# A change to a kernel

A Trainium2 kernel in raw Bass. Each change is traced through the code before it is run; then its result is given, and at the end why.

## The inputs

From the reference program:

~~~python
kernel_name = 'mk_flamingo_gated_d2_seqx_r2_d0c4ad'
~~~

The reference program's inputs, by name, type and shape:

~~~text
x: float32 [4, 1024, 1024]
ctx_2048: float32 [4, 1024, 1024]
g_xattn: float32 [2]
g_ffn: float32 [2]
L0_ffn_weight: float32 [1024, 1024]
L0_ffn_norm_weight: float32 [1024]
L1_ffn_router_w: float32 [1024, 8]
L1_ffn_Wa: float32 [8, 1024, 128]
L1_ffn_Wb: float32 [8, 128, 1024]
~~~

## The kernel

This version passes the check below. Parts that the changes do not touch are left out, as marked.

~~~python
from contextlib import ExitStack
import concourse.bass as bass
from concourse import mybir
P = 128
B, S, D = 4, 1024, 1024
TILES = B * S // P
PER_BATCH = S // P
KB = D // P
HALF = 512
E, RANK = 8, 128
HEAD_ROWS = 128
FP8_MAX, ACT_EPS, W_EPS = 448.0, 1e-4, 1e-6
# ... lines 13 to 18 left out
ROUND_INT = 1.5 * 2.0 ** 23
# ... lines 20 to 27 left out
AX = mybir.AxisListType
RMAX = bass.bass_isa.ReduceOp.max
RADD = bass.bass_isa.ReduceOp.add
ds = bass.ds
class Signal:
    def __init__(self, sem, per):
        self.sem, self.per = sem, per
    def at(self, tile, k=None, shift=0):
        return tile * self.per + (self.per * shift + (self.per if k is None else k))
def flamingo_two_layers(nc, x, ctx_in, g_xattn, g_ffn, w0, gamma, router_w, wa, wb, out):
    x_rows = x.rearrange("b s d -> (b s) d")
    c_rows = ctx_in.rearrange("b s d -> (b s) d")
    o_rows = out.rearrange("b s d -> (b s) d")
    x1_rows = nc.dram_tensor("x1_scratch", (B * S, D), F32, kind="Internal").ap()
    def rows(t, tile):
        return t[ds(tile * P, P), :]
    with ExitStack() as stack:
        def sb(name, shape, dt=F32):
            return stack.enter_context(nc.sbuf_tensor(name, shape, dt))
        def signal(name, per=1):
            return Signal(stack.enter_context(nc.semaphore(name)), per)
        tern = sb("tern", [P, KB, D], F16)
        wa_hi, wa_lo = sb("wa_hi", [P, KB, D], F16), sb("wa_lo", [P, KB, D], F16)
        wb_hi, wb_lo = sb("wb_hi", [P, E, D], F16), sb("wb_lo", [P, E, D], F16)
        arena = [sb(f"arena{i}", [P, KB * D], F16) for i in range(4)]
        slot = [sb(f"slot{i}", [P, D]) for i in range(13)]
# ... lines 54 to 56 left out
        rw_raw = sb("rw_raw", [P, KB, E])
        rw_hl = sb("rw_hl", [P, KB, 2 * E], F16)
        gate_in, gate = sb("gate_in", [P, 4]), sb("gate", [P, 4])
        neg_half, neg_one = sb("neg_half", [P, 1]), sb("neg_one", [P, 1])
        head_tab = sb("head_tab", [P, TILES, 4])
        row_tab = sb("row_tab", [P, TILES, 2])
        row_max = sb("row_max", [P, TILES])
        def lo_hi(t):
            v = t[:].bitcast(F16)
# ... lines 66 to 75 stand in the diff
        Q2, Q2T = lo_hi(slot[7])
        QHL = (lo_hi(slot[8]), lo_hi(slot[9]))
        T4HL, T4T = lo_hi(slot[10]), lo_hi(slot[11])
        PT = [a[:].rearrange("p (h j m) -> p h j m", h=2, j=KB) for a in arena[0:2]]
# ... lines 80 to 85 left out
        xam, xsafe, xrec, xk, xd, xt1, xt2, xdh, xdl = (small(f"xs{i}", KB) for i in range(9))
        cam, cab, csafe, crec, crk, cdq, ct1, ct2, cdh, cdl = (small(f"cs{i}", KB) for i in range(10))
        cham, crh, crow = small("cham"), small("crh"), small("crow", 4)
        est, emv, ea_, ec2, eab = small("est", 12), small("emv", 2), small("ea_"), small("ec2"), small("eab")
        wst, wfin, wtot = small("wst", 3 * KB), small("wfin", 4), small("wtot", 4)
        wsc, winv, wam, winvs, wamp, wab, ocol, rcol = (
            small("wsc"), small("winv"), small("wam", 3), small("winvs", 3), small("wamp", 3), small("wab"),
# ... lines 93 to 106 left out
        tp_hl = (tp16[:, 0:D], tp16[:, D:2 * D])
        turned = acc[:, 0, :].bitcast(F16)
        def blocks(ap):
            return ap.rearrange("p (k n) -> p k n", k=ap.shape[1] // P)
        def spread(ap, n=P):
            return ap.unsqueeze(2).to_broadcast([P, ap.shape[1], n])
        const_in, ids, gates, rw_in = signal("const_in", 16), signal("ids"), signal("gates"), signal("rw_in", 16)
        c_in, c_amax, c_red, c_safe, c_d = (signal("c_in", 16), signal("c_amax"), signal("c_red"), signal("c_safe"),
                                            signal("c_d", 3))
        c_rk, c_p, c_tab, c_dh = signal("c_rk"), signal("c_p", 8), signal("c_tab"), signal("c_dh")
        c_v, c_e, c_u, c_q, c_t, c_ev = (signal("c_v"), signal("c_e", 2), signal("c_u"), signal("c_q"), signal("c_t"),
                                         signal("c_ev"))
# ... lines 119 to 129 stand in the diff
        g_dve, g_pool = signal("g_dve"), signal("g_pool")
        xa_in, s2_y, s2_t, s2_qt, s2_mm, s2_x2 = (signal("xa_in", 16), signal("s2_y", 3), signal("s2_t"),
                                                  signal("s2_qt"), signal("s2_mm"), signal("s2_x2"))
        l3_st, l3_p, l3_t, l3_hi, l3_lo = (signal("l3_st", 3), signal("l3_p", 3), signal("l3_t"), signal("l3_hi"),
                                           signal("l3_lo"))
        kx_in, k_cur, k_hi, k_lo, k_t, k_ev = (signal("kx_in", 16), signal("k_cur"), signal("k_hi"), signal("k_lo"),
                                               signal("k_t", 2), signal("k_ev", 2))
        s_sc, s_mx, s_nb, s_exp, s_ri, s_pn = (signal("s_sc", 8), signal("s_mx", 8), signal("s_nb", 8),
                                               signal("s_exp", 8), signal("s_ri", 8), signal("s_pn", 8))
        s_pt, s_ph, s_pl, s_pv, s_x3 = (signal("s_pt", 8), signal("s_ph", 8), signal("s_pl", 8), signal("s_pv", 2),
                                        signal("s_x3", 2))
        l4_st, l4_p, l4_n, l4_t, l4_hi, l4_lo = (signal("l4_st", 3), signal("l4_p", 3), signal("l4_n", 4),
                                                 signal("l4_t"), signal("l4_hi"), signal("l4_lo"))
        m_t, m_ev, r_mm, r_d, r_exp, r_comb = (signal("m_t", 2), signal("m_ev", 2), signal("r_mm"), signal("r_d", 11),
                                               signal("r_exp"), signal("r_comb", 2))
        h_mm, h_s, h_hi, h_lo, h_t, h_ev = (signal("h_mm", 2), signal("h_s", 2), signal("h_hi", 2), signal("h_lo", 2),
                                            signal("h_t", 2), signal("h_ev", 2))
        o_mm, o_x4, o_out = signal("o_mm", 2), signal("o_x4", 2), signal("o_out", 16)
        pool_passed, dve_passed = (stack.enter_context(nc.semaphore(f"{e}_passed")) for e in ("pool", "dve"))
        block = stack.enter_context(nc.Block())
        def weight_tile(kind, r):
            if kind == 0:
                return w0[ds(r * P, P), :]
            if kind == 1:
                return wa[:, ds(r * P, P), :].rearrange("e k r -> k e r")
            return wb[ds(r, 1), :, :].rearrange("e r n -> (e r) n")
        def weight_slot(t, kind):
            return t[:].rearrange("p (e r) -> p e r", e=E) if kind == 1 else t[:]
        def run_phase1(eng, body):
            def straight(*steps):
                for j in steps:
                    body(j, j)
            def loop(start, end, unroll):
                with eng.Fori(0, (end - start) // unroll) as t:
# ... lines 164 to 171 stand in the diff
            straight(16, 17)
            loop(18, 22, 2)
            straight(22, 23, 24, 25)
            loop(26, 30, 2)
# ... lines 176 to 182 stand in the diff
            body(1, 1, False, True, True, True)
            with eng.Fori(1, TILES // 2 - 1) as t:
                body(t * 2, 0, True, True, True, True)
                body(t * 2 + 1, 1, True, True, True, True)
            body(TILES - 2, 0, True, True, True, True)
            body(TILES - 1, 1, True, True, True, False)
            body(TILES, 0, True, True, False, False)
            body(TILES + 1, 1, True, False, False, False)
        @block.sync
        def _(sp):
            sp.dma_start(gate_in[:, 0:2], g_xattn.partition_broadcast(P)).then_inc(const_in.sem, 16)
# ... lines 194 to 240 stand in the diff
            sp.wait_ge(g_dve.sem, 5)
            def load_k(n, first=False):
                if not first:
                    sp.wait_ge(k_lo.sem, k_lo.at(n, shift=-1))
                sp.dma_start(KX[:], rows(c_rows, n)).then_inc(kx_in.sem, 16)
            def load_xa(n, first=False):
                if not first:
                    sp.wait_ge(s2_x2.sem, s2_x2.at(n, shift=-1))
                sp.dma_start(XA[:], rows(x1_rows, n)).then_inc(xa_in.sem, 16)
            def store_out(n, par):
                sp.wait_ge(o_x4.sem, o_x4.at(n))
                sp.dma_start(rows(o_rows, n), X3[par]).then_inc(o_out.sem, 16)
# ... lines 253 to 264 left out
            with sp.Fori(1, TILES // 2 - 1) as t:
                body2(t * 2, 0, True, True)
                body2(t * 2 + 1, 1, True, True)
            for n in range(TILES - 2, TILES + 2):
                body2(n, n % 2, True, False)
            sp.wait_ge(o_out.sem, o_out.at(TILES - 1))
        @block.gpsimd
        def _(pool):
# ... lines 273 to 283 left out
            def split7(d, t1, t2, dh, dl, steps, n, k0, done):
# ... lines 285 to 288 left out
                pool.tensor_tensor(t2[:], t1[:], d[:], ALU.subtract).then_inc(steps.sem, 1)
                pool.wait_ge(steps.sem, steps.at(n, k0 + 2))
                pool.tensor_tensor(dh[:], t1[:], t2[:], ALU.subtract).then_inc(steps.sem, 1)
                pool.wait_ge(steps.sem, steps.at(n, k0 + 3))
                pool.tensor_tensor(dl[:], d[:], dh[:], ALU.subtract).then_inc(done.sem, 1)
            def c_block_max(n):
                pool.wait_ge(c_amax.sem, c_amax.at(n))
                pool.sem_inc(pool_passed, 1)
                pool.partition_all_reduce(cab[:], cam[:], P, RMAX).then_inc(c_red.sem, 1)
                pool.wait_ge(c_red.sem, c_red.at(n))
                pool.sem_inc(pool_passed, 1)
                pool.tensor_scalar(csafe[:], cab[:], W_EPS, None, ALU.max).then_inc(c_safe.sem, 1)
            def c_factors(n, first=False):
                pool.wait_ge(c_d.sem, c_d.at(n))
                if not first:
                    pool.wait_ge(c_ev.sem, c_ev.at(n, shift=-1))
                pool.sem_inc(pool_passed, 1)
                pool.tensor_scalar(crk[:], crec[:], FP8_MAX, None, ALU.mult).then_inc(c_rk.sem, 1)
                pool.tensor_scalar(cdq[:], csafe[:], crh[:], AMP / FP8_MAX, ALU.mult, ALU.mult).then_inc(c_p.sem, 1)
                split7(cdq, ct1, ct2, cdh, cdl, c_p, n, 1, c_dh)
                pool.tensor_scalar(crow[:, 0:1], crh[:], AMP, None, ALU.mult).then_inc(c_p.sem, 1)
                pool.tensor_scalar(crow[:, 1:2], cham[:], HEAD_ROWS ** -0.5 / (AMP * AMP), None,
                                   ALU.mult).then_inc(c_p.sem, 1)
                pool.tensor_scalar(crow[:, 2:3], cham[:], gate[:, 1:2], 1.0 / (AMP * PROB_AMP), ALU.mult,
                                   ALU.mult).then_inc(c_p.sem, 1)
                pool.tensor_scalar(crow[:, 3:4], cham[:], gate[:, 0:1], 1.0 / (AMP * AMP), ALU.mult,
                                   ALU.mult).then_inc(c_p.sem, 1)
                pool.wait_ge(c_p.sem, c_p.at(n))
                pool.tensor_copy(head_tab[:, ds(n, 1), :], crow[:].unsqueeze(1)).then_inc(c_tab.sem, 1)
            def c_round(n, first=False):
# ... lines 319 to 321 left out
                pool.tensor_tensor(CQ, CV[:], CE[:], ALU.subtract).then_inc(c_q.sem, 1)
            def x_rstd(n):
                pool.wait_ge(x_st.sem, x_st.at(n))
                pool.sem_inc(pool_passed, 1)
                pool.tensor_scalar(xa_[:], xmv[:, 1:2], LN_EPS, None, ALU.add).then_inc(x_p.sem, 1)
# ... lines 327 to 329 left out
            def x_factors(n, first=False):
                pool.wait_ge(x_am.sem, x_am.at(n, 2))
                if not first:
                    pool.wait_ge(x_hi.sem, x_hi.at(n, shift=-1))
                    pool.sem_inc(pool_passed, 1)
                    pool.wait_ge(x_lo.sem, x_lo.at(n, shift=-1))
                pool.sem_inc(pool_passed, 1)
                pool.tensor_scalar(xd[:], xsafe[:], AMP / FP8_MAX, None, ALU.mult).then_inc(x_p.sem, 1)
                split7(xd, xt1, xt2, xdh, xdl, x_p, n, 2, x_dh)
            def x_round(n):
                pool.wait_ge(x_u.sem, x_u.at(n))
                pool.tensor_tensor(XQ, XC[:], XS[:], ALU.subtract).then_inc(x_q.sem, 1)
            def e_sum(n):
                pool.wait_ge(e_tt.sem, e_tt.at(n))
                pool.wait_ge(xe_in.sem, xe_in.at(n))
                pool.tensor_tensor(XE[:], XE[:], XD[:], ALU.add).then_inc(e_add.sem, 1)
            def e_factors(n):
                pool.wait_ge(e_st.sem, e_st.at(n))
                pool.sem_inc(pool_passed, 1)
                pool.tensor_scalar(ea_[:], emv[:, 1:2], 1.0 + RMS_EPS, RMS_EPS * LN_EPS, ALU.mult,
                                   ALU.add).then_inc(e_p.sem, 1)
                pool.tensor_copy(row_tab[:, ds(n, 1), 0:1], emv[:, 0:1].unsqueeze(1)).then_inc(e_rm.sem, 1)
                pool.wait_ge(e_p.sem, e_p.at(n, 1))
                pool.tensor_tensor(ec2[:], ea_[:], neg_half[:], ALU.pow).then_inc(e_p.sem, 1)
                pool.wait_ge(e_p.sem, e_p.at(n))
                pool.tensor_copy(row_tab[:, ds(n, 1), 1:2], ec2[:].unsqueeze(1)).then_inc(e_rm.sem, 1)
            def e_row_max(n):
                pool.wait_ge(e_ab.sem, e_ab.at(n))
                pool.tensor_tensor(row_max[:, ds(n, 1)], eab[:], ec2[:], ALU.mult).then_inc(e_rm.sem, 1)
            def body(j, s):
# ... lines 360 to 378 stand in the diff
                if c_first:
                    c_round(j + 9, s == -9)
            def weight_scales():
                pool.wait_ge(wf_dve.sem, 4)
# ... lines 383 to 392 left out
                pool.tensor_scalar(wamp[:], winvs[:], AMP, None, ALU.mult).then_inc(wf_pool.sem, 1)
# ... lines 394 to 413 left out
            def ln_factors(n, st, p, mv, a, rs, nb, shift):
                pool.wait_ge(st.sem, st.at(n, shift=shift))
                pool.sem_inc(pool_passed, 1)
                pool.tensor_scalar(a[:], mv[:, 1:2], LN_EPS, 1.0 / (AMP * AMP), ALU.add, ALU.mult).then_inc(p.sem, 1)
# ... lines 418 to 422 left out
            def low_part(dst, full, hi, hi_sig, lo_sig, n, shift, k=None):
                pool.wait_ge(hi_sig.sem, hi_sig.at(n, k, shift))
                pool.tensor_tensor(dst, full, hi, ALU.subtract).then_inc(lo_sig.sem, 1)
# ... lines 426 to 474 left out
        def _(act):
            act.wait_ge(const_in.sem, 48)
            act.activation(gate[:], gate_in[:], ACT.Tanh).then_inc(gates.sem, 1)
            def centre(n, first=False):
# ... lines 479 to 482 left out
                act.activation(XC[:], XP[:], ACT.Identity, bias=xnegm[:], scale=1.0).then_inc(x_xc.sem, 1)
            def x_scale(n):
                act.wait_ge(x_k.sem, x_k.at(n))
                for k in range(KB):
# ... lines 487 to 498 stand in the diff
                act.wait_ge(x_q.sem, x_q.at(n))
                act.wait_ge(x_dh.sem, x_dh.at(n))
                if not first:
                    act.wait_ge(x_t.sem, x_t.at(n, shift=-1))
                for k in range(KB):
                    a = act.activation(XHL[0][:, k * P:(k + 1) * P], XQ[:, k * P:(k + 1) * P], ACT.Identity,
                                       scale=xdh[:, k:k + 1])
                a.then_inc(x_hi.sem, 1)
# ... lines 507 to 515 stand in the diff
                act.wait_ge(c_t.sem, c_t.at(n))
                act.wait_ge(c_dh.sem, c_dh.at(n))
                for w, d in ((w_hi[buf], cdh), (w_lo[buf], cdl)):
                    for k in range(KB):
                        a = act.activation(w[:, ds(nb * P + k * D, P)], turned[:, k * P:(k + 1) * P], ACT.Identity,
                                           scale=d[:, k:k + 1])
                a.then_inc(c_ev.sem, 1)
            def e_term(n, par, b, first):
                act.wait_ge(mm1.sem, mm1.at(n))
                act.wait_ge(c_tab.sem, PER_BATCH * (b + 1))
                if not first:
                    act.wait_ge(e_ab.sem, e_ab.at(n, shift=-1))
                for k in range(KB):
                    a = act.activation(XD[:, k * P:(k + 1) * P], sc[:, par, k * P:(k + 1) * P], ACT.Identity,
                                       scale=head_tab[:, b * PER_BATCH + k, 3:4])
                a.then_inc(e_tt.sem, 1)
            def weight_high(r):
                act.wait_ge(wp_in.sem, wp_in.at(r))
                act.activation(wa_hi[:, ds(r, 1), :], CV[:].unsqueeze(1), ACT.Identity,
                               scale=wamp[:, 0:1]).then_inc(w_hi_set.sem, 1)
                act.activation(wb_hi[:, ds(r, 1), :], CE[:].unsqueeze(1), ACT.Identity,
                               scale=wamp[:, 1:2]).then_inc(w_hi_set.sem, 1)
            def weight_evac(r):
                act.wait_ge(w_tt.sem, w_tt.at(r))
                act.copy(tern[:, :, ds(r * P, P)], blocks(turned)).then_inc(w_ev.sem, 1)
            def body(j, s):
                product, end, x_second, x_first, c_second, c_first, stat, prep = parts(s)
                b = s // PER_BATCH
                if s == TILES - 8:
                    act.wait_ge(wf_pool.sem, 8)
                if end:
# ... lines 547 to 565 stand in the diff
            def exp(n, c, par, first):
                act.wait_ge(s_nb.sem, s_nb.at(n, c + 1))
                if not first:
                    act.wait_ge(s_pt.sem, s_pt.at(n, c - 1))
                act.activation(PF[c % 2], sc[:, c % 2, :], ACT.Exp, bias=nbias[c % 2][:], scale=cur[par][:, 1:2],
                               accum_out=rsum[c % 2][:]).then_inc(s_exp.sem, 1)
            def prob_high(n, c, shift=0):
                act.wait_ge(s_pt.sem, s_pt.at(n, c + 1, shift))
                act.copy(PT[0][:, c // 4, :, (c % 4) * P:(c % 4 + 1) * P], blocks(tp[:])).then_inc(s_ph.sem, 1)
            def standardise(n, shift, src, t, p, rs, nb, t_sig):
                act.wait_ge(p.sem, p.at(n, shift=shift))
                act.activation(t[:], src, ACT.Identity, bias=nb[:], scale=rs[:]).then_inc(t_sig.sem, 1)
            def high_part(n, shift, t, hi, t_sig, hi_sig):
                act.wait_ge(t_sig.sem, t_sig.at(n, shift=shift))
                act.copy(hi, t[:]).then_inc(hi_sig.sem, 1)
            def evac(n, shift, dst, src, t_sig, ev_sig):
                for i in range(len(dst)):
                    act.wait_ge(t_sig.sem, t_sig.at(n, i + 1, shift))
                    act.copy(dst[i], src[i]).then_inc(ev_sig.sem, 1)
            def hidden_high(n, h):
                half = slice(h * HALF, (h + 1) * HALF)
                act.wait_ge(h_s.sem, h_s.at(n, h + 1, -1))
                act.copy(T4HL[0][:, half], T4[:, half]).then_inc(h_hi.sem, 1)
            def body2(n, par, before, prev, cur_, nxt):
# ... lines 590 to 598 left out
                if nxt:
                    evac(n, 1, (Q2T,), tp_hl, s2_t, s2_qt)
# ... lines 601 to 612 left out
                if prev:
                    evac(n, -1, T4T, tp_hl, m_t, m_ev)
# ... lines 615 to 632 left out
                if prev:
                    evac(n, -1, T4T, tp_hl, h_t, h_ev)
# ... lines 635 to 637 left out
                if nxt:
                    evac(n, 1, VHL[1 - par], tp_hl, k_t, k_ev)
            run_phase2(act, body2)
        @block.tensor
        def _(pe):
            pe.wait_ge(ids.sem, 3)
            def transposes16(dst, src, sig):
                for k in range(KB):
                    last = pe.transpose(dst[:, k * P:(k + 1) * P], src[:, k * P:(k + 1) * P], ident16[:])
                last.then_inc(sig.sem, 1)
            def three_pass_half(a, h, l_hi, l_lo, r_hi, r_lo, ks=range(KB)):
                cols = slice(h * HALF, (h + 1) * HALF)
                for k in ks:
# ... lines 651 to 653 left out
                    mm = pe.matmul(acc[:, a, :], lhs_lo, r_hi[:, k, cols], start=False, stop=k == KB - 1)
                return mm
            def c_turn(n, first):
# ... lines 657 to 659 left out
                transposes16(turned, CQ, c_t)
            def w_turn(r, first):
                pe.wait_ge(w_t.sem, w_t.at(r))
                if first:
                    pe.wait_ge(c_ev.sem, c_ev.at(TILES - 1))
                else:
                    pe.wait_ge(w_ev.sem, w_ev.at(r, shift=-1))
                transposes16(turned, CQ, w_tt)
            def x_turn(n, first):
                pe.wait_ge(x_hi.sem, x_hi.at(n))
# ... lines 670 to 675 stand in the diff
                hi, lo = XTs[par]
                for k in ks:
                    cols = slice(k * P, (k + 1) * P)
                    for lhs, rhs, start, stop in ((hi, w_hi[w], k == 0, False), (hi, w_lo[w], False, False),
                                                  (lo, w_hi[w], False, k == KB - 1)):
                        for h in range(2):
                            mm = pe.matmul(sc[:, par, h * HALF:(h + 1) * HALF], lhs[:, cols],
                                           rhs[:, k * D + h * HALF:k * D + (h + 1) * HALF], start=start, stop=stop)
                return mm
            early, late = range(KB // 2), range(KB // 2, KB)
            def body(j, s):
                has_product, end, x_second, x_first, c_second, c_first, stat, prep = parts(s)
# ... lines 688 to 693 stand in the diff
                    product(s % 2, b % 2, early)
                if c_second:
# ... lines 696 to 705 stand in the diff
            pe.wait_ge(w_lo_set.sem, w_lo_set.at(KB - 1))
            pe.wait_ge(w_hi_set.sem, w_hi_set.at(KB - 1))
            def scores(n, c, par, skip_free):
                if c == 0:
# ... lines 710 to 721 left out
            def turn_probs(n, c, shift=0):
                pe.wait_ge(s_pn.sem, s_pn.at(n, c + 1, shift))
                for j in range(KB):
                    t = pe.transpose(tp[:, j * P:(j + 1) * P], PF[c % 2][:, j * P:(j + 1) * P], ident[:])
                t.then_inc(s_pt.sem, 1)
            def values(n, h, par, shift, ks):
# ... lines 728 to 732 left out
                for j in ks:
# ... lines 734 to 736 left out
                    mm = pe.matmul(acc[:, h, :], v[1][:, cols], PT[0][:, h, j, :], start=False, stop=j == KB - 1)
                if ks[-1] == KB - 1:
                    mm.then_inc(s_pv.sem, 1)
            def ternary(n, h):
                for k in range(KB):
                    mm = pe.matmul(acc[:, h, :], Q2T[:, k * P:(k + 1) * P], tern[:, k, h * HALF:(h + 1) * HALF],
                                   start=k == 0, stop=k == KB - 1)
                return mm
            def body2(n, par, before, prev, cur_, nxt):
# ... lines 746 to 755 left out
                if before:
                    three_pass_half(0, 1, T4T[0], T4T[1], wb_hi, wb_lo, late).then_inc(o_mm.sem, 1)
# ... lines 758 to 763 left out
                if nxt:
# ... lines 765 to 769 left out
                    transposes16(tp_hl[0], Q2, s2_t)
                if prev:
                    values(n, 1, 1 - par, -1, late)
# ... lines 773 to 780 left out
                if nxt:
# ... lines 782 to 784 left out
                    ternary(n, 0)
# ... lines 786 to 792 left out
                if nxt:
                    if prev:
                        pe.wait_ge(s_x3.sem, s_x3.at(n, shift=-1))
                    ternary(n, 1).then_inc(s2_mm.sem, 1)
                if prev:
# ... lines 798 to 803 left out
                    for i in range(2):
                        transposes16(tp_hl[i], T4HL[i], m_t)
                if cur_:
                    scores(n, 4, par, False)
                if prev:
# ... lines 809 to 814 left out
                    for k in range(KB):
                        pe.matmul(acc[:, 1, 0:2 * E], T4T[0][:, k * P:(k + 1) * P], rw_hl[:, k, :],
                                  start=k == 0, stop=False)
                        mm = pe.matmul(acc[:, 1, 0:E], T4T[1][:, k * P:(k + 1) * P], rw_hl[:, k, 0:E],
                                       start=False, stop=k == KB - 1)
                    mm.then_inc(r_mm.sem, 1)
                    three_pass_half(0, 0, T4T[0], T4T[1], wa_hi, wa_lo).then_inc(h_mm.sem, 1)
# ... lines 822 to 829 left out
                if prev:
                    pe.wait_ge(r_d.sem, r_d.at(n, 2, -1))
                    three_pass_half(1, 1, T4T[0], T4T[1], wa_hi, wa_lo).then_inc(h_mm.sem, 1)
# ... lines 833 to 842 left out
                if prev:
# ... lines 844 to 849 left out
                    for i in range(2):
                        transposes16(tp_hl[i], T4HL[i], h_t)
                if cur_:
                    values(n, 0, par, 0, late)
# ... lines 854 to 864 left out
                if nxt:
# ... lines 866 to 871 left out
                    for i in range(2):
                        transposes16(tp_hl[i], KHL[1 - par][i], k_t)
                if prev:
                    three_pass_half(1, 0, T4T[0], T4T[1], wb_hi, wb_lo, late).then_inc(o_mm.sem, 1)
# ... lines 876 to 883 left out
        def _(dve):
# ... lines 885 to 890 left out
            def round_start(v, s, v_sig, e_sig, u_sig, n):
                dve.wait_ge(v_sig.sem, v_sig.at(n))
                dve.tensor_scalar(s[:].bitcast(U32), v[:].bitcast(U32), EXP_MASK, None,
                                  ALU.bitwise_and).then_inc(e_sig.sem, 1)
                dve.wait_ge(e_sig.sem, e_sig.at(n, 1))
# ... lines 896 to 904 stand in the diff
                if not first:
                    dve.wait_ge(c_tab.sem, c_tab.at(n, shift=-1))
                dve.tensor_reduce(cham[:], csafe[:], AX.X, ALU.max).then_inc(c_d.sem, 1)
                dve.reciprocal(crec[:], csafe[:]).then_inc(c_d.sem, 1)
                dve.wait_ge(c_d.sem, c_d.at(n, 1))
                dve.reciprocal(crh[:], cham[:]).then_inc(c_d.sem, 1)
            def x_stats(n):
                dve.wait_ge(x_in.sem, x_in.at(n))
                stats(XP, xst, xmv, x_st, n)
            def x_max(n):
                dve.wait_ge(x_xc.sem, x_xc.at(n))
                dve.tensor_reduce(xam[:], blocks(XC[:]), AX.X, ALU.max, apply_absolute_value=True)\
# ... lines 917 to 922 left out
                dve.wait_ge(x_am.sem, x_am.at(n, 3))
                dve.tensor_scalar(xk[:], xrec[:], xrstd[:], FP8_MAX, ALU.mult, ALU.mult).then_inc(x_k.sem, 1)
            def x_low(n, first):
                dve.wait_ge(x_q.sem, x_q.at(n))
# ... lines 927 to 933 stand in the diff
                    dve.wait_ge(e_rm.sem, e_rm.at(n, shift=-1))
                stats(XE, est, emv, e_st, n)
            def x1_max(n):
                dve.wait_ge(e_st.sem, e_st.at(n))
                dve.scalar_tensor_tensor(out=XD[:], in0=XE[:], scalar=emv[:, 0:1], in1=gamma_b[:],
# ... lines 939 to 970 stand in the diff
                dve.wait_ge(rw_in.sem, 16)
                dve.tensor_reduce(wfin[:, 3:4], rw_raw[:], AX.XY, ALU.max, apply_absolute_value=True)\
                   .then_inc(wf_dve.sem, 1)
                dve.wait_ge(wf_pool.sem, 4)
                dve.reciprocal(winv[:], wsc[:]).then_inc(wf_dve.sem, 1)
# ... lines 976 to 978 left out
                dve.tensor_scalar(rw_hl[:, :, 0:E], rw_raw[:], wamp[:, 2:3], None, ALU.mult).then_inc(wf_dve.sem, 1)
                dve.wait_ge(wf_dve.sem, 7)
                dve.scalar_tensor_tensor(out=rw_hl[:, :, E:2 * E], in0=rw_raw[:], scalar=wamp[:, 2:3],
                                         in1=rw_hl[:, :, 0:E], op0=ALU.mult, op1=ALU.subtract).then_inc(wf_dve.sem, 1)
            def body(j, s):
                product, end, x_second, x_first, c_second, c_first, stat, prep = parts(s)
                if s == TILES - 8:
                    weight_scales()
                if s == 1:
                    dve.wait_ge(const_in.sem, 48)
                if x_second:
                    x_low(j + 1, s == -1)
# ... lines 991 to 1015 stand in the diff
            dve.wait_ge(g_pool.sem, 2)
            dve.reciprocal(ginv[:], gsc[:]).then_inc(g_dve.sem, 1)
            dve.wait_ge(g_dve.sem, 2)
            dve.tensor_scalar(gq[:], ginv[:], QP, None, ALU.mult).then_inc(g_dve.sem, 1)
# ... lines 1020 to 1023 left out
            dve.wait_ge(w_ev.sem, w_ev.at(KB - 1))
            dve.wait_ge(x1_out.sem, x1_out.at(TILES - 1))
            dve.tensor_copy(gmax[:], gq[:]).then_inc(g_dve.sem, 1)
            def quantise(n):
                dve.wait_ge(xa_in.sem, xa_in.at(n, shift=1))
                dve.scalar_tensor_tensor(out=Y[:], in0=XA[:], scalar=row_tab[:, ds(n + 1, 1), 0], in1=gamma_b[:],
                                         op0=ALU.subtract, op1=ALU.mult).then_inc(s2_y.sem, 1)
                dve.wait_ge(s2_y.sem, s2_y.at(n, 1, 1))
                dve.tensor_scalar(Y[:], Y[:], row_tab[:, ds(n + 1, 1), 1], ROUND_INT, ALU.mult,
                                  ALU.add).then_inc(s2_y.sem, 1)
                dve.wait_ge(s2_y.sem, s2_y.at(n, 2, 1))
                dve.tensor_scalar(Q2, Y[:], ROUND_INT, QP, ALU.subtract, ALU.min).then_inc(s2_y.sem, 1)
            def finish_x2(n, par):
                dve.wait_ge(s2_mm.sem, s2_mm.at(n, shift=1))
                dve.scalar_tensor_tensor(out=X2[1 - par][:], in0=acc[:].rearrange("p h n -> p (h n)"),
                                         scalar=c2col[:], in1=XA[:], op0=ALU.mult, op1=ALU.add).then_inc(s2_x2.sem, 1)
                dve.wait_ge(s2_x2.sem, s2_x2.at(n, shift=1))
                stats(X2[1 - par], st3, mv3, l3_st, n, 1)
            def split_keys(n, par):
                dve.tensor_copy(cur[1 - par][:].unsqueeze(1), head_tab[:, ds(n + 1, 1), :]).then_inc(k_cur.sem, 1)
# ... lines 1044 to 1048 left out
                dve.scalar_tensor_tensor(out=lo, in0=KX[:], scalar=cur[1 - par][:, 0:1], in1=hi, op0=ALU.mult,
                                         op1=ALU.subtract).then_inc(k_lo.sem, 1)
            def row_maxima(n, c, par):
                dve.wait_ge(s_sc.sem, s_sc.at(n, c + 1))
                dve.tensor_reduce(nmx[c % 2][:], sc[:, c % 2, :], AX.X, ALU.max, negate=True).then_inc(s_mx.sem, 1)
# ... lines 1054 to 1056 left out
            def prob_low(n, c, shift=0):
                dve.wait_ge(s_ph.sem, s_ph.at(n, c + 1, shift))
                cols = slice((c % 4) * P, (c % 4 + 1) * P)
                dve.tensor_tensor(PT[1][:, c // 4, :, cols], blocks(tp[:]), PT[0][:, c // 4, :, cols],
                                  ALU.subtract).then_inc(s_pl.sem, 1)
            def finish_x3(n, h, par, shift=0):
                dve.wait_ge(s_pv.sem, s_pv.at(n, h + 1, shift))
                cols = slice(h * HALF, (h + 1) * HALF)
                dve.scalar_tensor_tensor(out=X3[par][:, cols], in0=acc[:, h, :], scalar=cur[par][:, 2:3],
                                         in1=X2[par][:, cols], op0=ALU.mult, op1=ALU.add).then_inc(s_x3.sem, 1)
            def route(n):
# ... lines 1068 to 1075 left out
                step(dve.tensor_tensor(lg1[:], acc[:, 1, 0:E], lg0[:], ALU.add))
# ... lines 1077 to 1084 left out
                step(dve.scalar_tensor_tensor(out=lmask[:], in0=experts[:], scalar=placef[:, 1:2], in1=lone[:],
                                              op0=ALU.is_equal, op1=ALU.add))
                dve.wait_ge(r_exp.sem, r_exp.at(n, shift=-1))
                step(dve.tensor_tensor(lpick[:], lexp[:], lmask[:], ALU.mult))
                step(dve.tensor_reduce(lsum[:], lpick[:], AX.X, ALU.add))
# ... lines 1090 to 1093 left out
            def weigh_hidden(n, h):
                dve.wait_ge(h_mm.sem, h_mm.at(n, h + 1, -1))
                cols = slice(h * HALF, (h + 1) * HALF)
                dve.tensor_tensor(blocks(T4[:, cols]), blocks(acc[:, h, :]), spread(comb[:, 4 * h:4 * h + 4]),
                                  ALU.mult).then_inc(h_s.sem, 1)
            def finish_x4(n, h, x, shift):
                dve.wait_ge(o_mm.sem, o_mm.at(n, h + 1, shift))
                cols = slice(h * HALF, (h + 1) * HALF)
                dve.scalar_tensor_tensor(out=x[:, cols], in0=acc[:, 1 - h, :], scalar=ocol[:], in1=x[:, cols],
                                         op0=ALU.mult, op1=ALU.add).then_inc(o_x4.sem, 1)
# ... lines 1104 to 1155 left out
def kernel(**inputs):
# ... lines 1157 to 1162 left out
    for name in _INS:
        a = _np.ascontiguousarray(inputs[name])
        arrays[f"in_{name}"] = a
        args.append(nc.dram_tensor(f"in_{name}", a.shape, _mybir.dt.from_np(a.dtype), kind="ExternalInput").ap())
# ... lines 1167 to 1170 left out
~~~

## The check

Each version is built for the chip and then run in the instruction-level simulator with its race detector on. The run must end, and the outputs must be finite and agree with the reference within bounds. A version can fail by a data race, a semaphore race, a deadlock, NaN or inf, wrong values, a read of memory that it has not written, or a refusal by the build. The simulator fills memory that was never written with NaN and refuses most reads of bytes that still belong to an earlier tile.

## Change 1, to the kernel above

~~~diff
--- before.py
+++ after.py
@@ -66,10 +66,13 @@
             return v[:, 0:D], v[:, D:2 * D]
         def small(name, n=1):
             return sb(name, [P, n])
-        XP, XC, XS, XE, XD, C, CV, CE, WS = (slot[i] for i in (0, 1, 2, 3, 4, 5, 6, 7, 8))
+        XP, XC, XS, XE, XD, CV, CE = (slot[i] for i in (0, 1, 2, 3, 4, 6, 7))
+        C = (slot[5], slot[8])
         XHL = lo_hi(slot[9])
         XTs = (lo_hi(slot[10]), lo_hi(slot[11]))
         XQ, CQ = lo_hi(slot[12])
+        WS = (slot[3], slot[4], slot[11])
+        W0 = slot[5]
         w_hi = [arena[0], arena[2]]
         w_lo = [arena[1], arena[3]]
         XA, X2, KX, Y, T3, T4 = slot[0], (slot[1], slot[2]), slot[3], slot[4], slot[5], slot[6]
@@ -119,11 +122,11 @@
         x_in, x_st, x_p, x_rs, x_xc, x_am, x_k = (signal("x_in", 16), signal("x_st", 3), signal("x_p", 5),
                                                   signal("x_rs", 2), signal("x_xc"), signal("x_am", 3), signal("x_k"))
         x_dh, x_v, x_e, x_u, x_q = signal("x_dh"), signal("x_v"), signal("x_e", 2), signal("x_u"), signal("x_q")
-        x_hi, x_lo, x_t, x_ev = signal("x_hi"), signal("x_lo"), signal("x_t", 2), signal("x_ev", 2)
+        x_hi, x_lo, x_t, x_ev, x_evl = signal("x_hi"), signal("x_lo"), signal("x_t", 2), signal("x_ev"), signal("x_evl")
         mm1, e_tt, xe_in, e_add, x1_out = (signal("mm1"), signal("e_tt"), signal("xe_in", 16), signal("e_add"),
                                            signal("x1_out", 16))
         e_st, e_y, e_ab, e_p, e_rm = signal("e_st", 3), signal("e_y"), signal("e_ab"), signal("e_p", 2), signal("e_rm", 3)
-        ws_in, ws_red = signal("ws_in", 16), signal("ws_red")
+        ws_in, ws_red = signal("ws_in", 48), signal("ws_red", 3)
         wf_dve, wf_pool = signal("wf_dve"), signal("wf_pool")
         wp_in, w_t, w_tt, w_ev = signal("wp_in", 48), signal("w_t", 3), signal("w_tt"), signal("w_ev")
         w_hi_set, w_lo_set = signal("w_hi_set", 2), signal("w_lo_set", 2)
@@ -164,8 +167,8 @@
                     for i in range(unroll):
                         body(t * unroll + (start + i), start + i)
             straight(-9, -8)
-            loop(-7, -2, 1)
-            straight(-2, -1, 0, 1)
+            loop(-7, -3, 2)
+            straight(-3, -2, -1, 0, 1)
             loop(2, 8, 2)
             straight(8, 9)
             loop(10, 16, 2)
@@ -176,7 +179,7 @@
             straight(30, 31, 32)
         def parts(s):
             return (0 <= s < TILES, s >= 1, -1 <= s < TILES - 1, -2 <= s < TILES - 2, -8 <= s < TILES - 8,
-                    s < TILES - 9, -8 <= s < 16, TILES - 8 <= s < TILES)
+                    s < TILES - 9, s < -1, TILES - 8 <= s < TILES)
         def run_phase2(eng, body):
             body(-1, 1, False, False, False, True)
             body(0, 0, False, False, True, True)
@@ -194,47 +197,50 @@
             sp.dma_start(gate_in[:, 2:4], g_ffn.partition_broadcast(P)).then_inc(const_in.sem, 16)
             sp.dma_start(gamma_b[:], gamma.partition_broadcast(P)).then_inc(const_in.sem, 16)
             sp.dma_start(rw_raw[:], router_w.rearrange("(k p) e -> p k e", p=P)).then_inc(rw_in.sem, 16)
-            def load_c(n, first):
-                if not first:
-                    sp.wait_ge(c_v.sem, c_v.at(n, shift=-1))
-                sp.dma_start(C[:], rows(c_rows, n)).then_inc(c_in.sem, 16)
+            def load_c(n, par, free):
+                if free:
+                    sp.wait_ge(c_v.sem, c_v.at(n, shift=-2))
+                sp.dma_start(C[par][:], rows(c_rows, n)).then_inc(c_in.sem, 16)
             def load_x(n, first):
                 if not first:
                     sp.wait_ge(x_xc.sem, x_xc.at(n, shift=-1))
                 sp.dma_start(XP[:], rows(x_rows, n)).then_inc(x_in.sem, 16)
-            def load_stat(kind, i, r, first):
-                if not first:
-                    sp.wait_ge(ws_red.sem, ws_red.at(i, shift=-1))
-                sp.dma_start(weight_slot(WS, kind), weight_tile(kind, r)).then_inc(ws_in.sem, 16)
+            def load_stat(r, first):
+                if not first:
+                    sp.wait_ge(ws_red.sem, ws_red.at(r, shift=-1))
+                for kind, t in enumerate(WS):
+                    sp.dma_start(weight_slot(t, kind), weight_tile(kind, r)).then_inc(ws_in.sem, 16)
             def load_prep(r, first):
                 if first:
                     sp.wait_ge(c_q.sem, c_q.at(TILES - 1))
                 else:
                     sp.wait_ge(w_lo_set.sem, w_lo_set.at(r, shift=-1))
-                for kind, t in enumerate((C, CV, CE)):
+                for kind, t in enumerate((W0, CV, CE)):
                     sp.dma_start(weight_slot(t, kind), weight_tile(kind, r)).then_inc(wp_in.sem, 16)
             def store_x1(n):
                 sp.wait_ge(e_add.sem, e_add.at(n))
                 sp.dma_start(rows(x1_rows, n), XE[:]).then_inc(x1_out.sem, 16)
             def load_xe(n, first):
-                if not first:
+                if first:
+                    sp.wait_ge(ws_red.sem, ws_red.at(KB - 1))
+                else:
                     sp.wait_ge(x1_out.sem, x1_out.at(n, shift=-1))
                     sp.wait_ge(e_y.sem, e_y.at(n, shift=-1))
                 sp.dma_start(XE[:], rows(x_rows, n)).then_inc(xe_in.sem, 16)
             def body(j, s):
                 product, end, x_second, x_first, c_second, c_first, stat, prep = parts(s)
+                if s >= 2:
+                    store_x1(j - 2)
                 if x_first:
                     load_x(j + 2, s == -2)
+                if end:
+                    load_xe(j - 1, s == 1)
                 if c_first:
-                    load_c(j + 9, s == -9)
+                    load_c(j + 9, (s + 9) % 2, s >= -7)
                 if stat:
-                    load_stat(s // PER_BATCH + 1, j + 8, j - s // PER_BATCH * PER_BATCH, s == -8)
+                    load_stat(j + 9, s == -9)
                 if prep:
                     load_prep(j - (TILES - 8), s == TILES - 8)
-                if s >= 2:
-                    store_x1(j - 2)
-                if end:
-                    load_xe(j - 1, s == 1)
             run_phase1(sp, body)
             store_x1(TILES - 1)
             sp.wait_ge(x1_out.sem, x1_out.at(TILES - 1))
@@ -360,19 +366,18 @@
                 product, end, x_second, x_first, c_second, c_first, stat, prep = parts(s)
                 if s == TILES - 8:
                     weight_scales()
-                if end:
-                    e_sum(j - 1)
                 if x_first:
                     x_rstd(j + 2)
                 if c_first:
                     c_block_max(j + 9)
                 if end:
-                    e_factors(j - 1)
+                    e_sum(j - 1)
+                if c_first:
+                    c_factors(j + 9, s == -9)
                 if x_first:
                     x_factors(j + 2, s == -2)
-                if c_first:
-                    c_factors(j + 9, s == -9)
                 if end:
+                    e_factors(j - 1)
                     e_row_max(j - 1)
                 if x_first:
                     x_round(j + 2)
@@ -487,12 +492,12 @@
                     a = act.activation(XC[:, k * P:(k + 1) * P], XC[:, k * P:(k + 1) * P], ACT.Identity,
                                        scale=xk[:, k:k + 1])
                 a.then_inc(x_v.sem, 1)
-            def c_scale(n, first):
+            def c_scale(n, par, first):
                 act.wait_ge(c_rk.sem, c_rk.at(n))
                 if not first:
                     act.wait_ge(c_q.sem, c_q.at(n, shift=-1))
                 for k in range(KB):
-                    a = act.activation(CV[:, k * P:(k + 1) * P], C[:, k * P:(k + 1) * P], ACT.Identity,
+                    a = act.activation(CV[:, k * P:(k + 1) * P], C[par][:, k * P:(k + 1) * P], ACT.Identity,
                                        scale=crk[:, k:k + 1])
                 a.then_inc(c_v.sem, 1)
             def x_high(n, first):
@@ -507,9 +512,8 @@
             def x_evac(n, par, free):
                 if free:
                     act.wait_ge(mm1.sem, mm1.at(n, shift=-2))
-                for i in range(2):
-                    act.wait_ge(x_t.sem, x_t.at(n, i + 1))
-                    act.copy(XTs[par][i], tp_hl[i]).then_inc(x_ev.sem, 1)
+                act.wait_ge(x_t.sem, x_t.at(n, 1))
+                act.copy(XTs[par][0], tp_hl[0]).then_inc(x_ev.sem, 1)
             def c_parts(n, buf, nb, free):
                 if free is not None:
                     act.wait_ge(mm1.sem, free)
@@ -547,19 +551,18 @@
                     e_term(j - 1, (s - 1) % 2, (s - 1) // PER_BATCH, s == 1)
                 if x_second:
                     x_high(j + 1, s == -1)
-                if prep:
-                    weight_high(j - (TILES - 8))
                 if x_first:
                     centre(j + 2, s == -2)
+                if x_second:
+                    x_evac(j + 1, (s + 1) % 2, s >= 1)
                 if c_second:
                     c_parts(j + 8, (b + 1) % 2, j - b * PER_BATCH, PER_BATCH * b if b >= 1 else None)
                 if x_first:
                     x_scale(j + 2)
                 if c_first:
-                    c_scale(j + 9, s == -9)
-                if x_second:
-                    x_evac(j + 1, (s + 1) % 2, s >= 1)
+                    c_scale(j + 9, (s + 9) % 2, s == -9)
                 if prep:
+                    weight_high(j - (TILES - 8))
                     weight_evac(j - (TILES - 8))
             run_phase1(act, body)
             act.wait_ge(g_dve.sem, 5)
@@ -670,6 +673,7 @@
                 pe.wait_ge(x_lo.sem, x_lo.at(n))
                 if not first:
                     pe.wait_ge(x_ev.sem, x_ev.at(n, shift=-1))
+                    pe.wait_ge(x_evl.sem, x_evl.at(n, shift=-1))
                 for i in range(2):
                     transposes16(tp_hl[i], XHL[i], x_t)
             def product(par, w, ks):
@@ -688,6 +692,7 @@
                 b = s // PER_BATCH
                 if has_product:
                     pe.wait_ge(x_ev.sem, x_ev.at(j))
+                    pe.wait_ge(x_evl.sem, x_evl.at(j))
                     pe.wait_ge(c_ev.sem, c_ev.at(PER_BATCH * (b + 1) - 1))
                     if s >= 2:
                         pe.wait_ge(e_tt.sem, e_tt.at(j, shift=-2))
@@ -696,10 +701,10 @@
                     c_turn(j + 8, s == -8)
                 if x_second:
                     x_turn(j + 1, s == -1)
+                if has_product:
+                    product(s % 2, b % 2, late).then_inc(mm1.sem, 1)
                 if prep:
                     w_turn(j - (TILES - 8), s == TILES - 8)
-                if has_product:
-                    product(s % 2, b % 2, late).then_inc(mm1.sem, 1)
             run_phase1(pe, body)
             pe.wait_ge(g_dve.sem, 5)
             pe.wait_ge(w_ev.sem, w_ev.at(KB - 1))
@@ -896,9 +901,9 @@
                 dve.tensor_scalar(s[:], s[:], FP8_MIN_NORMAL, ROUND_FP8, ALU.max, ALU.mult).then_inc(e_sig.sem, 1)
                 dve.wait_ge(e_sig.sem, e_sig.at(n, 2))
                 dve.tensor_tensor(v[:], v[:], s[:], ALU.add).then_inc(u_sig.sem, 1)
-            def c_max(n):
+            def c_max(n, par):
                 dve.wait_ge(c_in.sem, c_in.at(n))
-                dve.tensor_reduce(cam[:], blocks(C[:]), AX.X, ALU.max, apply_absolute_value=True)\
+                dve.tensor_reduce(cam[:], blocks(C[par][:]), AX.X, ALU.max, apply_absolute_value=True)\
                    .then_inc(c_amax.sem, 1)
             def c_recips(n, first):
                 dve.wait_ge(c_safe.sem, c_safe.at(n))
@@ -927,7 +932,15 @@
                 dve.wait_ge(x_dh.sem, x_dh.at(n))
                 if not first:
                     dve.wait_ge(x_t.sem, x_t.at(n, shift=-1))
-                dve.tensor_tensor(blocks(XHL[1]), blocks(XQ), spread(xdl[:]), ALU.mult).then_inc(x_lo.sem, 1)
+                for k in range(KB):
+                    v = dve.tensor_scalar(XHL[1][:, k * P:(k + 1) * P], XQ[:, k * P:(k + 1) * P], xdl[:, k:k + 1], None,
+                                          ALU.mult)
+                v.then_inc(x_lo.sem, 1)
+            def x_evac(n, par, free):
+                if free:
+                    dve.wait_ge(mm1.sem, mm1.at(n, shift=-2))
+                dve.wait_ge(x_t.sem, x_t.at(n))
+                dve.tensor_copy(XTs[par][1], tp_hl[1]).then_inc(x_evl.sem, 1)
             def x1_stats(n, first):
                 dve.wait_ge(e_add.sem, e_add.at(n))
                 if not first:
@@ -939,32 +952,32 @@
                                          op0=ALU.subtract, op1=ALU.mult).then_inc(e_y.sem, 1)
                 dve.wait_ge(e_y.sem, e_y.at(n))
                 dve.tensor_reduce(eab[:], XD[:], AX.X, ALU.max, apply_absolute_value=True).then_inc(e_ab.sem, 1)
-            def weight_stat(kind, i):
-                dve.wait_ge(ws_in.sem, ws_in.at(i))
-                dve.tensor_reduce(wst[:, ds(i, 1)], WS[:], AX.X, ALU.add if kind == 0 else ALU.max,
-                                  apply_absolute_value=True).then_inc(ws_red.sem, 1)
-            def weight_prep(r):
+            def weight_stat(r):
+                dve.wait_ge(ws_in.sem, ws_in.at(r))
+                for kind, t in enumerate(WS):
+                    dve.tensor_reduce(wst[:, ds(r + kind * KB, 1)], t[:], AX.X, ALU.add if kind == 0 else ALU.max,
+                                      apply_absolute_value=True).then_inc(ws_red.sem, 1)
+            def ternary(r, first):
                 dve.wait_ge(wp_in.sem, wp_in.at(r))
-                dve.tensor_scalar(C[:], C[:], winv[:], 1.0, ALU.mult, ALU.min).then_inc(w_t.sem, 1)
+                dve.tensor_scalar(W0[:], W0[:], winv[:], 1.0, ALU.mult, ALU.min).then_inc(w_t.sem, 1)
                 dve.wait_ge(w_t.sem, w_t.at(r, 1))
-                dve.tensor_scalar(C[:], C[:], -1.0, ROUND_INT, ALU.max, ALU.add).then_inc(w_t.sem, 1)
-                dve.wait_ge(w_hi_set.sem, w_hi_set.at(r, 1))
-                dve.scalar_tensor_tensor(out=wa_lo[:, ds(r, 1), :], in0=CV[:].unsqueeze(1), scalar=wamp[:, 0:1],
-                                         in1=wa_hi[:, ds(r, 1), :], op0=ALU.mult,
-                                         op1=ALU.subtract).then_inc(w_lo_set.sem, 1)
+                dve.tensor_scalar(W0[:], W0[:], -1.0, ROUND_INT, ALU.max, ALU.add).then_inc(w_t.sem, 1)
                 dve.wait_ge(w_t.sem, w_t.at(r, 2))
-            def weight_prep_end(r, first):
                 if first:
                     dve.wait_ge(c_t.sem, c_t.at(TILES - 1))
                 else:
                     dve.wait_ge(w_tt.sem, w_tt.at(r, shift=-1))
-                dve.tensor_scalar(CQ, C[:], ROUND_INT, None, ALU.subtract).then_inc(w_t.sem, 1)
-                dve.wait_ge(w_hi_set.sem, w_hi_set.at(r, 2))
+                dve.tensor_scalar(CQ, W0[:], ROUND_INT, None, ALU.subtract).then_inc(w_t.sem, 1)
+            def weight_low(r):
+                dve.wait_ge(w_hi_set.sem, w_hi_set.at(r))
+                dve.scalar_tensor_tensor(out=wa_lo[:, ds(r, 1), :], in0=CV[:].unsqueeze(1), scalar=wamp[:, 0:1],
+                                         in1=wa_hi[:, ds(r, 1), :], op0=ALU.mult,
+                                         op1=ALU.subtract).then_inc(w_lo_set.sem, 1)
                 dve.scalar_tensor_tensor(out=wb_lo[:, ds(r, 1), :], in0=CE[:].unsqueeze(1), scalar=wamp[:, 1:2],
                                          in1=wb_hi[:, ds(r, 1), :], op0=ALU.mult,
                                          op1=ALU.subtract).then_inc(w_lo_set.sem, 1)
             def weight_scales():
-                dve.wait_ge(ws_red.sem, 3 * KB)
+                dve.wait_ge(ws_red.sem, ws_red.at(KB - 1))
                 dve.tensor_reduce(wfin[:, 0:1], wst[:, 0:KB], AX.X, ALU.add).then_inc(wf_dve.sem, 1)
                 dve.tensor_reduce(wfin[:, 1:2], wst[:, KB:2 * KB], AX.X, ALU.max).then_inc(wf_dve.sem, 1)
                 dve.tensor_reduce(wfin[:, 2:3], wst[:, 2 * KB:3 * KB], AX.X, ALU.max).then_inc(wf_dve.sem, 1)
@@ -991,25 +1004,27 @@
                 if x_first:
                     x_stats(j + 2)
                 if c_first:
-                    c_max(j + 9)
-                if end:
-                    x1_stats(j - 1, s == 1)
+                    c_max(j + 9, (s + 9) % 2)
                 if x_first:
                     x_max(j + 2)
                 if c_first:
                     c_recips(j + 9, s == -9)
                 if end:
+                    x1_stats(j - 1, s == 1)
+                if x_second:
+                    x_evac(j + 1, (s + 1) % 2, s >= 1)
+                if end:
                     x1_max(j - 1)
                 if prep:
-                    weight_prep(j - (TILES - 8))
+                    ternary(j - (TILES - 8), s == TILES - 8)
                 if x_first:
                     round_start(XC, XS, x_v, x_e, x_u, j + 2)
+                if stat:
+                    weight_stat(j + 9)
                 if c_first:
                     round_start(CV, CE, c_v, c_e, c_u, j + 9)
-                if stat:
-                    weight_stat(s // PER_BATCH + 1, j + 8)
                 if prep:
-                    weight_prep_end(j - (TILES - 8), s == TILES - 8)
+                    weight_low(j - (TILES - 8))
             run_phase1(dve, body)
             dve.wait_ge(e_rm.sem, e_rm.at(TILES - 1))
             dve.tensor_reduce(gmax[:], row_max[:], AX.X, ALU.max).then_inc(g_dve.sem, 1)
~~~

### Trace

1. The hunks in order.
- Slot aliases: C becomes (slot5, slot8), WS becomes (slot3, slot4, slot11), W0 is slot5. XE is slot3, XD is slot4 and slot 11 backs XTs[1].
- Signals: x_ev is 1 per tile, x_evl is new, ws_in is 48, ws_red is 3.
- Loop: -7..-4 unrolled by two, with -3 made straight. `stat` becomes s < -1.
- SP: load_c gets a parity and a wait two tiles back. load_stat loads three tiles. load_xe waits for ws_red on its first trip. Stores move to the front.
- Pool: e_sum, c_factors and e_factors are reordered.
- ACT: c_scale uses C[par], x_evac copies one half only, weight_high moves later.
- PE: x_evl waits are added, and the late product comes before w_turn.
- DVE: c_max uses C[par], x_low is split in KB, x_evac is new, weight_stat and ternary/weight_low are regrouped.

2. Trip coverage. `loop(-7, -3, 2)` runs t = 0, 1, so j = -7, -6, -5, -4 with s = -7, -6. Then come -3..1 straight. `stat` holds for s = -9..-2, so r = j+9 runs 0..7, eight trips of three reductions. Columns `r + kind * KB` reach 23 of 3*KB = 24. Parity (s+9)%2 in the loops matches j, since each step is two. The counts agree.

3. Do the statistics slots collide with their later owners?
- Slot 3: load_xe at s = 1 waits `ws_red.at(KB - 1)` = 24, so all reductions are complete.
- Slot 4: the first XD writer is ACT e_term(0), which waits mm1 = 1. PE raised that after x_evl(0), a DVE increment at s = -1 that follows weight_stat(7) at s = -2 in DVE's FIFO.
- Slot 11: XTs[1] is first written at s = 0 after x_t(1), which needs x_lo(1), again later on DVE.

All three are closed.

4. ws_in: three DMAs share it, but the wait is for 48(r+1), and load_stat(r) waits `ws_red.at(r, shift=-1)` = 3r. DVE raises that only after ws_in reached 48r. No increment of group r can precede the wait of group r-1, so the count has a single meaning.

5. Does c_in keep that property? The old load_c(n) waited c_v of n-1, which followed c_max(n-1), hence one DMA in flight. The new code is `if free: sp.wait_ge(c_v.sem, c_v.at(n, shift=-2))` with free = s >= -7. By hand:
- s = -9: load_c(0) into slot5, no wait; then load_stat(0), first, no wait.
- s = -8: load_c(1) into slot8, no wait, `then_inc(c_in.sem, 16)`. Nothing on SP between these two loads waits for DMA 0 to land.
- DVE at s = -9: `dve.wait_ge(c_in.sem, c_in.at(n))`, that is c_in >= 16, then it reduces C[0].

So DMA 0 and DMA 1 both add to c_in while DVE waits for 16.

6. Can the queue order rescue it? Both are on SP. The Trainium skill (DMA page) says completion is not FIFO per issuing engine, and that the semaphore climbs by one as each engine lands. It names this very case: two DMAs in flight sharing one semaphore let a wait for 16(k+1) pass before DMA k has landed. With sixteen engines each, twelve from DMA 0 plus four from DMA 1 make 16, while four engines' rows of slot5 are still missing.

7. Middle trip, n = 10: load_c(10) waits c_v.at(8) = 9. c_v(8) comes from c_scale(8) and says nothing about DMA 9. DVE's c_max(9) waits for 160, which increments of DMA 9 or DMA 10 can supply. Last trip, n = 31: load_c(31) waits c_v(29), while c_max(30) waits for 496. The ambiguity recurs throughout. No other wait on the path of c_max names the landing of its own tile.

8. Buffer reuse on C itself: load_c(n) overwrites C[n%2] after c_v(n-2). That follows c_amax(n-2) through Pool's c_rk, so both readers are finished. The slot reuse is right; only the arrival signal is weak.

9. x_evac split. ACT waits `x_t.at(n, 1)` and reads tp_hl[0]. DVE waits x_t.at(n) = 2n+2 and reads tp_hl[1]. x_turn waits both x_ev and x_evl before rewriting; product waits both before reading XTs. Both writers wait mm1(n-2) when s >= 1. tp16's placement is left out, but its halves are one bank long each, and ACT already read half 0 while PE wrote half 1. DVE reading fp16 from PSUM is legal by the PSUM page. No collision appears.

10. x_low: KB tensor_scalar calls with scalar `xdl[:, k:k+1]`, incrementing on the last. DVE is FIFO, and x_factors waits x_lo(n-1) before rewriting xdl. Same product as before.

11. Deadlock by order, at a middle s:
- DVE x1_stats(j-1) needs e_sum. Pool reaches that after x_rstd and c_block_max, fed by x_stats and c_max earlier on DVE.
- c_factors needs c_recips, which precedes x1_stats, and c_ev(j+8). ACT reaches that one after x_evac(j+1), and PE's x_turn needs only x_hi and x_lo from early in the body.
- PE's late product precedes w_turn and needs nothing from prep. store_x1(j-2) needs Pool body j-1, whose loads SP issued in body j-1.

No cycle is seen in the printed lines.

12. Prep, s = 24..31. load_prep(0) waits c_q(31), so C[0], CV and CE are idle. ternary raises w_t to 3r+3. weight_low waits w_hi_set.at(r) = 2r+2 and raises w_lo_set by two, after CQ has consumed W0. load_prep(r+1) waits that. CQ waits c_t(31) or w_tt(r-1). Order and counts hold.

13. Weighing. Slot aliasing, the split evacuation, prep and ordering close. One fault stands: c_in >= 16(n+1) can be satisfied by increments of load n and load n+1, from the very first pair. A landing before the reduction is likely in time, so values may well come out right, but the ambiguous wait is visible to a race check on every schedule. The forecast is a semaphore race on c_in, ahead of the data race on C that it implies. The doubt is whether the check treats DMAs of one queue as finishing in order.

Verdict before the run: it fails with a semaphore race (chance of passing: 27 in 100).

### Result

The version failed with a semaphore race.

~~~text
SemaphoreRace: DVE (I-10173) waits for semaphore $104 c_in >= 16, which can be met by SP (I-56) (incremented it to 16) and also by SP (I-60) (incremented it to 32): on hardware the wait may pass after either.
~~~

## Trying a fix

Steps 5 to 7 found it. I-56 and I-60 are the SP loads of tiles 0 and 1, raising $104 c_in to 16 and 32; I-10173 is DVE's `c_max(0)` wait for 16. The arrival count must be separate for each buffer of `C`.

~~~diff
--- before.py
+++ after.py
@@ -115,5 +115,6 @@
             return ap.unsqueeze(2).to_broadcast([P, ap.shape[1], n])
         const_in, ids, gates, rw_in = signal("const_in", 16), signal("ids"), signal("gates"), signal("rw_in", 16)
-        c_in, c_amax, c_red, c_safe, c_d = (signal("c_in", 16), signal("c_amax"), signal("c_red"), signal("c_safe"),
+        c_in, c_amax, c_red, c_safe, c_d = ((signal("c_in0", 8), signal("c_in1", 8)),
+                                            signal("c_amax"), signal("c_red"), signal("c_safe"),
                                             signal("c_d", 3))
         c_rk, c_p, c_tab, c_dh = signal("c_rk"), signal("c_p", 8), signal("c_tab"), signal("c_dh")
@@ -201,5 +202,5 @@
                 if free:
                     sp.wait_ge(c_v.sem, c_v.at(n, shift=-2))
-                sp.dma_start(C[par][:], rows(c_rows, n)).then_inc(c_in.sem, 16)
+                sp.dma_start(C[par][:], rows(c_rows, n)).then_inc(c_in[par].sem, 16)
             def load_x(n, first):
                 if not first:
@@ -903,5 +904,5 @@
                 dve.tensor_tensor(v[:], v[:], s[:], ALU.add).then_inc(u_sig.sem, 1)
             def c_max(n, par):
-                dve.wait_ge(c_in.sem, c_in.at(n))
+                dve.wait_ge(c_in[par].sem, c_in[par].at(n, 16 - 8 * par))
                 dve.tensor_reduce(cam[:], blocks(C[par][:]), AX.X, ALU.max, apply_absolute_value=True)\
                    .then_inc(c_amax.sem, 1)
~~~

Even tiles wait for 8n+16 and odd tiles for 8n+8, so tiles 0 and 1 both need 16, and tiles 2 and 3 both need 32. The next load on a count waits for `c_v` of tile n-2, which follows that tile's `c_max` wait. One more semaphore is used. The remaining risk is a hidden fault in the reordered bodies or the split evacuation, where the printed order shows none. Chance of passing: 85 in 100.

The patched version passed the check.

The pass confirms that the race on `c_in` is gone and that no second fault stopped this version in the check; it was not run on a chip. The patch cures the fault: each count now has one load in flight at its wait, and both buffers and the two-tile distance stay. It costs one more semaphore and gives up no overlap. The other hunks passed only together, so none is proven alone.

## Why change 1 failed

The rule comes from the message and the Trainium skill's DMA page: a wait may not ask for only part of what the DMAs in flight on one semaphore add, because engines finish independently. `ws_in` counts three DMAs at once, but its wait asks for the whole 48 of the group. Before the change `c_v.at(n, shift=-1)` left one load of `C` in flight.

Stale data could be read: the page reports stale partitions on trn2, in one test program, in this arrangement.

The trace in hindsight. The forecast was right, for the right cause. Steps 5 and 6 decided it, and step 7's case of load 10 holds. Two steps are false in part. Step 7 says that the ambiguity recurs throughout, and gives n = 31 as a case. From s = 2 on, SP runs `store_x1(j - 2)` before `load_c(j + 9)`, and its wait for `e_add` needs Pool's `e_sum(j - 2)`. In the preceding Pool body that comes after `c_block_max(j + 8)`, which waits for `c_amax` of tile j + 8. So loads 11 to 31 are ordered after the `c_max` wait of the tile before, and only loads 1 to 10 can meet that wait early. Step 11 says x_turn "needs only x_hi and x_lo". `x_turn(n)` also waits `x_ev.at(n, shift=-1)` and, new here, `x_evl.at(n, shift=-1)`, as step 9 itself records. Both are raised in the preceding body, so no cycle follows.

Step 9 rests on the left-out placement of `tp16`, and step 11 on printed lines only. The result settles step 13's doubt: the check does not take one queue's DMAs as finishing in order. The patched version keeps the rest of the change, so no second fault stopped it in that run. The data race on `C` named in step 13 was not reported.

To carry over. Follow the other waits on the issuing engine too, since they may order a load after the wait. Correct buffer reuse does not show that.
